# A change to a kernel

A Trainium2 kernel in Tile. Each change is traced through the code before it is run; then its result is given, and at the end why.

## The inputs

From the reference program:

~~~python
kernel_name = 'mk_xattn_seq_d2_seqx_r4_96f1b7'
~~~

The reference program's inputs, by name, type and shape:

~~~text
x: float32 [8, 256, 256]
ctx_1024: float32 [8, 256, 256]
L0_xattn_mmha_wq: float32 [256, 256]
L0_xattn_mmha_wq_b: float32 [256]
L0_xattn_mmha_wk: float32 [256, 256]
L0_xattn_mmha_wk_b: float32 [256]
L0_xattn_mmha_wv: float32 [256, 256]
L0_xattn_mmha_wv_b: float32 [256]
L0_xattn_mmha_wo: float32 [256, 256]
L0_xattn_mmha_wo_b: float32 [256]
L0_xattn_mha_wq: float32 [256, 256]
L0_xattn_mha_wq_b: float32 [256]
L0_xattn_mha_wk: float32 [256, 256]
L0_xattn_mha_wk_b: float32 [256]
L0_xattn_mha_wv: float32 [256, 256]
L0_xattn_mha_wv_b: float32 [256]
L0_xattn_mha_wo: float32 [256, 256]
L0_xattn_mha_wo_b: float32 [256]
L0_xattn_ln1_g: float32 [256]
L0_xattn_ln1_b: float32 [256]
L0_xattn_ln2_g: float32 [256]
L0_xattn_ln2_b: float32 [256]
L0_xattn_ln3_g: float32 [256]
L0_xattn_ln3_b: float32 [256]
L0_xattn_ffn_w1: float32 [256, 1024]
L0_xattn_ffn_b1: float32 [1024]
L0_xattn_ffn_w2: float32 [1024, 256]
L0_xattn_ffn_b2: float32 [256]
L1_xattn_sa_wq: float32 [256, 256]
L1_xattn_sa_bq: float32 [256]
L1_xattn_sa_wk: float32 [256, 256]
L1_xattn_sa_bk: float32 [256]
L1_xattn_sa_wv: float32 [256, 256]
L1_xattn_sa_bv: float32 [256]
L1_xattn_sa_wo: float32 [256, 256]
L1_xattn_sa_bo: float32 [256]
L1_xattn_ca_wq: float32 [256, 256]
L1_xattn_ca_bq: float32 [256]
L1_xattn_ca_wk: float32 [256, 256]
L1_xattn_ca_bk: float32 [256]
L1_xattn_ca_wv: float32 [256, 256]
L1_xattn_ca_bv: float32 [256]
L1_xattn_ca_wo: float32 [256, 256]
L1_xattn_ca_bo: float32 [256]
L1_xattn_ln1_g: float32 [256]
L1_xattn_ln1_b: float32 [256]
L1_xattn_ln2_g: float32 [256]
L1_xattn_ln2_b: float32 [256]
L1_xattn_ln3_g: float32 [256]
L1_xattn_ln3_b: float32 [256]
L1_xattn_router_w: float32 [256, 8]
L1_xattn_router_b: float32 [8]
L1_xattn_e_w1: float32 [8, 256, 1024]
L1_xattn_e_b1: float32 [8, 1024]
L1_xattn_e_w2: float32 [8, 1024, 256]
L1_xattn_e_b2: float32 [8, 256]
~~~

## The kernel

This version passes the check below. Parts that the changes do not touch are left out, as marked.

~~~python
from contextlib import ExitStack
import concourse.bass as bass
import concourse.tile as tile
from concourse import mybir
from concourse.bass import ts
from concourse.masks import make_causal_mask, make_identity
from concourse._compat import with_exitstack
FP = mybir.dt.float32
AF = mybir.ActivationFunctionType
ALU = mybir.AluOpType
AX = mybir.AxisListType
PSUM = bass.MemoryType.PSUM
P = 128
B, S, D = 8, 256, 256
H, DK = 16, 16
NT = S // P
NC = D // P
FF = 1024
NF = FF // P
NE = 8
TILES = B * NT
EPS = 1e-5
MASKED = -1e30
ISQ = 0.25
ATTN = [
# ... lines 26 to 30 left out
V_BQ, V_BK, V_BV = (0, 8, 10, 12), (2, 14, 16, 18), (20, 22, 24, 26)
V_LN, V_B1 = (4, 28, 32, 36, 40), 44
V_FIRST, V_ROWS = 8, 52
LNS = ["L0_xattn_ln1", "L0_xattn_ln2", "L0_xattn_ln3", "L1_xattn_ln1", "L1_xattn_ln2"]
SLOTS_OF = dict(
# ... lines 36 to 39 left out
CAP = B * S
SLOTS = 39 * P
MT = SLOTS // P
ROW = D + 2 * NE
CLEAR = 12
EPS_US = 0.02
PAIR_US = 0.3
TURN_US = {"all": 0.1, "rows": 0.21, "columns": 0.145}
STEP = 0.28
class Value:
    def __init__(self, store, name, shape=None, dtype=FP):
        self.store, self.name, self.shape, self.dtype = store, name, shape, dtype
        self.writers, self.readers = [], []
        self.slot = self.tile = None
        self.left, self.free, self.at = 0, 0.0, 0.0
class Piece:
    __slots__ = "engine busy delay emit deps values half kind batch rank then waits ready done".split()
class Plan:
    def __init__(self, stores):
        self.stores = stores
        self.free = {k: [0.0] * n for k, (n, _) in stores.items()}
        self.pieces = []
        self.batch = 0
        self.under_way = None
    def put(self, value, slot, at):
        value.slot, value.free, value.at = slot, at, at
        self.free[value.store][slot] = None
        self.make(value)
        return value
    def make(self, v):
        if v.tile is None:
            v.tile = self.stores[v.store][1](v)
    def add(self, engine, busy, delay, emit, reads=(), writes=(), changes=(), half=None, deps=(), kind=None):
        w = Piece()
        w.engine, w.busy, w.delay, w.emit, w.half = engine, busy, delay, emit, half
        w.kind = kind or ("all" if half is None else "rows")
        need = list(deps)
        for v in reads:
            need += v.writers
        for v in changes:
            need += v.writers + v.readers
        for v in writes:
            need += v.readers
        for v in reads:
            v.readers.append(w)
        for v in (*writes, *changes):
            v.writers.append(w)
        w.values = list(dict.fromkeys([*reads, *writes, *changes]))
        if self.under_way is not None:
            w.values.append(self.under_way)
        for v in w.values:
            v.left += 1
        w.deps = list(dict.fromkeys(need))
        w.batch = self.batch
        w.then, w.waits, w.done = [], len(w.deps), None
        w.ready = max((v.at for v in w.values), default=0.0)
        for d in w.deps:
            d.then.append(w)
        self.pieces.append(w)
        return w
    def slots_at(self, pieces):
        need = {}
        for v in dict.fromkeys(v for w in pieces for v in w.values):
            if v.slot is None:
                need[v.store] = need.get(v.store, 0) + 1
        at = 0.0
        for store, n in need.items():
            free = sorted(x for x in self.free[store] if x is not None)
            if len(free) < n:
                return None
            at = max(at, free[n - 1])
        return at
# ... lines 112 to 131 left out
        of = {}
# ... lines 133 to 154 left out
            def partner(start, w):
                for at, o in sorted(can, key=lambda c: c[1].rank):
                    if o.half is not None and o.half != w.half and at <= start + PAIR_US:
                        both = self.slots_at([w, o])
                        if both is not None and both <= max(start, at) + 1e-9:
                            return max(start, at), o
                return None
            def rank(c):
                lone = e == "PE" and c[1].half is not None and partner(*c) is None
                return (lone, c[1].rank)
# ... lines 165 to 181 left out
    def issue(self):
        for group in self.order():
            for w in group:
                for v in w.values:
                    self.make(v)
            steps = [w.emit() for w in group]
            if group[0].half is not None:
                for parts in zip(*steps):
                    for part in parts:
                        for step in part:
                            step()
@with_exitstack
def decoder_layers(ctx: ExitStack, tc: tile.TileContext, a: dict, out: bass.AP):
    nc = tc.nc
    const = ctx.enter_context(tc.tile_pool(name="const", bufs=1))
    def ctile(name, shape):
        return const.tile(shape, FP, name=name, tag=name)
    x_in = a["x"].rearrange("b (t p) d -> b p t d", p=P)
    ctx_in = a["ctx_1024"].rearrange("b (t p) d -> b p t d", p=P)
    ident = ctile("ident", [P, P])
    make_identity(nc, ident)
    nhalf = ctile("nhalf", [P, NT])
    nc.gpsimd.memset(nhalf, -0.5)
    between = ctile("between", [1, 1])
    warm = ctile("warm", [1, 1])
    nhalf4 = ctile("nhalf4", [P, 4])
    nc.gpsimd.memset(nhalf4, -0.5)
    f1 = ctile("f1", [P, NC, FF])
    f2 = ctile("f2", [P, NF, D])
    vT = ctile("vT", [P, V_ROWS])
    eb2 = ctile("eb2", [NE, D])
    rw = ctile("rw", [P, NC, NE])
    rb = ctile("rb", [P, NE])
    b1v = ctile("b1v", [P, NF, NE])
    w1_rows = a["L1_xattn_e_w1"].rearrange("e (p c) f -> (e p) (c f)", c=NC)
    w2_rows = a["L1_xattn_e_w2"].rearrange("e (a p j) d -> (e a p) (j d)", p=P, j=2)
    def load_w1(w1, rows):
        nc.sync.dma_start(out=w1.rearrange("p c f -> p (c f)"), in_=w1_rows[rows, :])
    def load_w2(w2, rows):
        nc.sync.dma_start(
            out=w2.rearrange("p (a j) d -> p a (j d)", j=2),
            in_=w2_rows[rows, :].rearrange("(a p) x -> p a x", p=P),
        )
    scatters = []
    xs = tc.dram_tile([NE * CAP + P, ROW], FP, name="xs")
    ys = tc.dram_tile([B * S + P, D], FP, name="ys")
    def tb(name, *shape):
        return ctile(name, [P, *shape])
    def tt(o, x, y, op):
        nc.vector.tensor_tensor(o, x, y, op)
    def count(name, shape, pattern, base=0):
        t = tb(name, *shape)
        nc.gpsimd.iota(
            t, pattern=pattern, base=base, channel_multiplier=0, allow_small_or_imprecise_dtypes=True
        )
        return t
    mine = tb("mine", MT, NE)
    regs = const.tile([P, MT, 2], mybir.dt.int32, name="regs", tag="regs")
    def slot_table(tokens):
        after, begin, end = tb("after", MT, NE), tb("begin", NE), tb("end", NE)
        late, where = tb("late", MT), tb("where", MT, 2)
        def over_mt(t):
            return t.unsqueeze(1).to_broadcast([P, MT, NE])
        def tiles_of():
            more, tiles, cum = tb("more", NE, CAP // P), tb("tiles", NE), tb("cum", NE, NE)
            tt(more, tokens().unsqueeze(2).to_broadcast([P, NE, CAP // P]), steps, ALU.is_gt)
            nc.vector.tensor_reduce(tiles, more, AX.X, ALU.add)
            nc.vector.tensor_scalar(tiles[:, 0:1], tiles[:, 0:1], 1.0, None, ALU.max)
            tt(cum, upto, tiles.unsqueeze(1).to_broadcast([P, NE, NE]), ALU.mult)
            nc.vector.tensor_reduce(end, cum, AX.X, ALU.add)
            tt(begin, end, tiles, ALU.subtract)
        def mine_of():
            nc.vector.tensor_scalar(late, tile_no[:, :, 0], end[:, NE - 1 : NE], None, ALU.is_ge)
            tt(mine, tile_no, over_mt(begin), ALU.is_ge)
            tt(after, tile_no, over_mt(end), ALU.is_ge)
            nc.vector.memset(after[:, :, NE - 1 : NE], 0.0)
            tt(mine, mine, after, ALU.subtract)
        def where_of():
            tt(after, mine, over_mt(e_row), ALU.mult)
            nc.vector.tensor_reduce(where[:, :, 0], after, AX.X, ALU.add)
            nc.vector.scalar_tensor_tensor(begin, begin, -float(P), cap_row, ALU.mult, ALU.add)
            tt(after, mine, over_mt(begin), ALU.mult)
        def regs_of():
            row, gap = tb("row", MT), tb("gap", MT)
            nc.vector.tensor_reduce(row, after, AX.X, ALU.add)
            nc.vector.scalar_tensor_tensor(row, tile_no[:, :, 0], float(P), row, ALU.mult, ALU.add)
            nc.vector.tensor_scalar(gap, row, -1.0, float(NE * CAP), ALU.mult, ALU.add)
            tt(gap, gap, late, ALU.mult)
            tt(where[:, :, 1], row, gap, ALU.add)
            nc.vector.tensor_copy(regs, where)
        return [(1.4, tiles_of), (1.8, mine_of), (1.7, where_of), (1.5, regs_of)]
    def row_tile(pool, name):
        t = pool.tile([P, D], FP, name="r_" + name, tag="r_" + name)
        nc.sync.dma_start(out=t, in_=a[name].partition_broadcast(P))
        return t
    def over_tiles(row, n):
        return row.unsqueeze(1).to_broadcast([P, n, D])
    with ExitStack() as st:
        wpool = st.enter_context(tc.tile_pool(name="wpool", bufs=1))
        stage = st.enter_context(tc.tile_pool(name="stage", bufs=1))
        work = st.enter_context(tc.tile_pool(name="work", bufs=1))
        psum = st.enter_context(tc.tile_pool(name="psum", bufs=1, space=PSUM))
        def wtile(name, shape):
            return wpool.tile(shape, FP, name=name, tag=name)
        def bank_tile(slot, shape, name):
            return psum.tile(shape, FP, name=name, tag=f"bank{slot}")
        def slot_tile(v):
            return work.tile(v.shape, v.dtype, name=v.name, tag=f"{v.store}{v.slot}")
# ... lines 290 to 297 left out
        LOAD_US = 4.2
        clock = [3.0]
        given = {}
        def loaded_by(kb):
            clock[0] += LOAD_US * kb / 1024
            return clock[0]
        def give(name, at):
            given[name] = plan.put(Value("given", name), len(given), at)
        def load_rows(name, src, b):
            v = Value(name, f"{name}_{b}", [P, NT, D])
            plan.put(v, b, loaded_by(256))
            nc.sync.dma_start(out=v.tile, in_=src[b])
            return v
        vrows = stage.tile([V_FIRST, P], FP, name="vrows", tag="vrows")
        vrows2 = stage.tile([V_ROWS - V_FIRST, P], FP, name="vrows2", tag="vrows2")
        def vector_rows(at, n, name):
            t, at = (vrows, at) if at < V_FIRST else (vrows2, at - V_FIRST)
            nc.scalar.dma_start(out=t[at : at + n, :], in_=a[name].rearrange("(c p) -> c p", p=P))
        def ln_vectors(i):
            vector_rows(V_LN[i], NC, LNS[i] + "_g")
            vector_rows(V_LN[i] + 2, NC, LNS[i] + "_b")
# ... lines 319 to 339 left out
        one = wtile("one", [P, 2])
# ... lines 341 to 345 left out
        def key_biases(i):
            for s in range(2):
                nc.vector.tensor_scalar(
                    kbias[:, s, i, :],
                    vT[:, V_BK[i] : V_BK[i] + NC],
                    kmask[:, s : s + 1],
                    one[:, s : s + 1],
                    ALU.mult,
                    ALU.add,
                )
# ... lines 356 to 359 left out
        def load_projections(i):
            names = ATTN[i]
            for k, name in (("k", names[2]), ("q", names[0]), ("v", names[4])):
                aw[i][k] = wtile(f"w{k}{i}", [P, NC, D])
                nc.sync.dma_start(out=aw[i][k], in_=a[name].rearrange("(c p) d -> p c d", p=P))
                give(f"w{k}{i}", loaded_by(256))
        def load_output(i):
            aw[i]["o"] = wtile(f"wo{i}", [P, NC, D])
            nc.sync.dma_start(out=aw[i]["o"], in_=a[ATTN[i][6]].rearrange("(c p) d -> p c d", p=P))
            aw[i]["bo"] = row_tile(wpool, ATTN[i][7])
            give(f"wo{i}", loaded_by(384))
# ... lines 371 to 376 left out
        load_output(1)
        nc.sync.dma_start(out=f1, in_=a["L0_xattn_ffn_w1"].rearrange("(c p) f -> p c f", p=P))
        nc.sync.dma_start(out=f2, in_=a["L0_xattn_ffn_w2"].rearrange("(f p) d -> p f d", p=P))
        give("f1", loaded_by(1024))
        give("f2", loaded_by(1024))
# ... lines 382 to 385 left out
        for i in (1, 2, 3):
            for part in "gb":
                ln_rows[i, part] = row_tile(const if i == 3 else wpool, f"L1_xattn_ln{i}_{part}")
        nc.sync.dma_start(out=rw, in_=a["L1_xattn_router_w"].rearrange("(c p) e -> p c e", p=P))
        nc.sync.dma_start(out=rb, in_=a["L1_xattn_router_b"].partition_broadcast(P))
        nc.sync.dma_start(out=eb2, in_=a["L1_xattn_e_b2"])
        erows = stage.tile([4 * NE, 2 * P], FP, name="erows", tag="erows")
        nc.sync.dma_start(
            out=erows, in_=a["L1_xattn_e_b1"].rearrange("e (a f) -> (e a) f", f=2 * P)
        )
        give("rows", loaded_by(1024))
        xs_blocks = xs.rearrange("(n p) r -> p n r", p=P)
        def clear_slots(part):
            n0, n1 = (CLEAR * part, min(CLEAR * part + CLEAR, NE * CAP // P + 1))
            nc.scalar.dma_start(
                out=xs_blocks[:, n0:n1, :],
                in_=empty.unsqueeze(1).to_broadcast([P, n1 - n0, ROW]),
            )
        cmask = wtile("cmask", [P, 2 * P])
        nc.gpsimd.memset(cmask[:, 0:P], 0.0)
        make_causal_mask(nc, cmask[:, P:], mask_val=MASKED)
        masked = wtile("masked", [P, S])
        for t in m_sp:
            nc.gpsimd.memset(t, 0.0)
        for t in v_sp:
            nc.gpsimd.memset(t, 1.0)
        def numbers(name, shape, pattern, base=0, mult=0):
            t = const.tile(shape, FP, name=name, tag=name)
            nc.gpsimd.iota(
                t,
                pattern=pattern,
                base=base,
                channel_multiplier=mult,
                allow_small_or_imprecise_dtypes=True,
            )
            return t
        rev = numbers("rev", [P, NE], [[-1, NE]], NE)
        first_slot = numbers("first_slot", [P, NE], [[CAP, NE]])
        out_row = numbers("out_row", [P, TILES, 1], [[P, TILES], [0, 1]], 0, 1)
        ones = ctile("ones", [P, P])
        nc.gpsimd.memset(ones, 1.0)
        before = ctile("before", [P, P])
        nc.gpsimd.affine_select(
            out=before,
            in_=ones,
            compare_op=ALU.is_ge,
            fill=0.0,
            base=-1,
            pattern=[[1, P]],
            channel_multiplier=-1,
        )
        empty = stage.tile([P, ROW], FP, name="empty", tag="empty")
        nc.gpsimd.memset(empty, 0.0)
        nc.sync.dma_start(out=ys[B * S :, :], in_=empty[:, 0:D])
        nc.gpsimd.iota(
            empty[:, D + NE : D + NE + 1],
            pattern=[[0, 1]],
            base=B * S,
            channel_multiplier=1,
            allow_small_or_imprecise_dtypes=True,
        )
        steps = count("steps", [NE, CAP // P], [[0, NE], [P, CAP // P]])
        tile_no = count("tile_no", [MT, NE], [[1, MT], [0, NE]])
        upto = count("upto", [NE, NE], [[1, NE], [-1, NE]])
        nc.gpsimd.tensor_scalar(upto, upto, 0.0, None, ALU.is_ge)
        e_row = count("e_row", [NE], [[P, NE]])
        cap_row = count("cap_row", [NE], [[CAP, NE]])
        hot_sum = [const.tile([P, NT + 1, NE], FP, name=f"hs{b}", tag=f"hs{b}") for b in range(B)]
        nc.gpsimd.memset(hot_sum[0][:, 0, :], 0.0)
        add = plan.add
        def bank(name, *shape):
            return Value("bank", name, [P, *shape])
        def pe(n, emit, reads, writes, columns=256, passes=2, **kw):
            busy = n * passes * columns / 256 * 0.2145
            return add("PE", busy, 0.25, emit, reads, writes, **kw)
        def dve(columns, emit, reads=(), writes=(), changes=(), **kw):
            return add("DVE", 0.07 + columns * 0.00104, 0.15, emit, reads, writes, changes, **kw)
        def act(columns, emit, reads=(), writes=(), changes=(), more=0.0, **kw):
            busy = 0.07 + more + columns * 0.00082
            return add("ACT", busy, 0.2, emit, reads, writes, changes, **kw)
        def pool(columns, emit, reads=(), writes=(), changes=(), **kw):
            busy = 0.1 + columns * 0.00228
            return add("POOL", busy, 0.1, emit, reads, writes, changes, **kw)
        def transposed(x, ln=None):
            ps, xT = bank("tps", NC, S), Value("hT", "hT", [P, NC, S])
            def turn():
                for t in range(NT):
                    for c in range(NC):
                        nc.tensor.transpose(
                            ps.tile[:, c, ts(t, P)], x.tile[:, t, ts(c, P)], ident
                        )
            pe(4, turn, [x], [ps], P, 1)
            if ln is None:
                act(2 * S, lambda: nc.scalar.copy(xT.tile, ps.tile), [ps], [xT])
                return xT
            def scaled(c):
                g, b = V_LN[ln] + c, V_LN[ln] + 2 + c
                nc.scalar.activation(
                    xT.tile[:, c, :],
                    ps.tile[:, c, :],
                    AF.Identity,
                    bias=vT[:, b : b + 1],
                    scale=vT[:, g : g + 1],
                )
            for c in range(NC):
                act(S, lambda c=c: scaled(c), [ps, given["first vectors"]], [xT], more=0.17)
            return xT
        def matmuls(ps, pairs):
            for n, (lhsT, rhs) in enumerate(pairs):
                nc.tensor.matmul(ps, lhsT=lhsT, rhs=rhs, start=(n == 0), stop=(n == len(pairs) - 1))
        def attention(i, hT, kvT, xb, causal, y):
# ... lines 497 to 505 left out
                def keys(s):
                    nc.scalar.activation(
                        k[c].tile[:, s, :],
                        ps.tile,
                        AF.Identity,
                        bias=kbias[:, s, i, c : c + 1],
                        scale=kmask[:, s : s + 1],
                    )
# ... lines 514 to 531 left out
            def values(t):
# ... lines 533 to 549 left out
                )
            def rows(j, s, n):
                return slice(32 * j, 32 * j + (32 if s else n))
            def steps(sc, lhsT, rhs, at):
                def step(s, n):
                    nc.tensor.matmul(
                        sc[n].tile[:, at(s), :], lhsT=lhsT(s, n), rhs=rhs(s, n), start=True, stop=True
                    )
                return [[lambda s=s, n=n: step(s, n) for n in range(2)] for s in range(2)]
# ... lines 559 to 563 left out
                        def lhsT(s, n, half=half, qc=qc):
                            return q[c].tile[rows(2 * half + n, s, DK), s, ts(qc, P)]
                        def rhs(s, n, half=half, keys=keys):
                            return k[c].tile[rows(2 * half + n, s, DK), s, 0:keys]
# ... lines 568 to 603 left out
                def turn():
                    for qc in range(NT):
                        nc.tensor.transpose(ps.tile[:, ts(qc, P)], m[c].tile[:, qc, :], ident)
                pe(2, turn, [m[c]], [ps], P, 1)
                def less():
                    for s in range(2):
                        t = q[c].tile[:, s, :]
                        nc.vector.scalar_tensor_tensor(
                            t, ps.tile, one[:, s : s + 1], t, ALU.mult, ALU.add
                        )
# ... lines 614 to 620 left out
                        def lhsT(s, n, half=half, kc=kc):
                            return k[c].tile[rows(2 * half + n, s, DK + 1), s, ts(kc, P)]
                        def rhs(s, n, half=half, q0=q0):
                            return q[c].tile[rows(2 * half + n, s, DK + 1), s, q0:S]
# ... lines 625 to 632 left out
                        def exp(n, half=half, kc=kc, q0=q0, sc=sc):
                            nc.scalar.activation(
                                p.tile[:, kc, 2 * half + n, :, q0:S], sc[n].tile, AF.Exp, scale=ISQ
                            )
# ... lines 637 to 673 left out
                def turn():
                    for qc in range(NT):
                        for s in range(2):
                            nc.tensor.transpose(
                                ps.tile[:, qc, s, :], osum.tile[:, s, ts(qc, P)], ident
                            )
# ... lines 680 to 694 left out
                def turn_back():
                    for t in range(NT):
                        nc.tensor.transpose(back.tile[:, ts(t, P)], o.tile[:, t, :], ident)
# ... lines 698 to 732 left out
        def more_vectors():
            ps = Value("bank", "vps2", [P, V_ROWS - V_FIRST])
            n = V_ROWS - V_FIRST
            pe(1, lambda: nc.tensor.transpose(ps.tile, vrows2, ident[:n, :n]), [given["vectors"]], [ps], P, 1)
            def copy():
                nc.vector.tensor_copy(vT[:, V_FIRST:], ps.tile)
                for i in range(1, 4):
                    key_biases(i)
            return [dve(200, copy, [ps])]
        def expert_biases():
            ps = bank("eps", 2, 4 * NE)
            def turn():
                for j in range(2):
                    nc.tensor.transpose(
                        ps.tile[:, j, :],
                        erows.rearrange("r (p j) -> r j p", j=2)[:, j, :],
                        ident[: 4 * NE, : 4 * NE],
                    )
            pe(1, turn, [given["rows"]], [ps], P, 1)
            def copy():
                for j in range(2):
                    nc.vector.tensor_copy(
                        b1v.rearrange("p (a j) e -> p j e a", j=2)[:, j],
                        ps.tile[:, j, :].rearrange("p (e a) -> p e a", a=4),
                    )
# ... lines 758 to 764 left out
            def widen():
                at = V_BV[i]
                row = vT[:, at : at + NC].unsqueeze(2)
                nc.vector.tensor_copy(wide.tile, row.to_broadcast([P, NC, P]))
# ... lines 769 to 785 left out
        def new_x(name):
            return Value("x", name, [P, NT, D])
        def plus_row(x, row, deps=()):
            xb = Value("xb", "xb", [P, NT, D])
            pool(
                NT * D,
                lambda: nc.gpsimd.tensor_tensor(xb.tile, x.tile, over_tiles(row, NT), ALU.add),
                [x],
                [xb],
                deps=deps,
            )
            return xb
        def gain_and_bias(hn, v, gain, bias, part=slice(None), deps=()):
            pool(
                NT * D,
# ... lines 801 to 814 left out
        def normal(x):
            st, hn = Value("st", "st", [P, NT, 9]), Value("hn", "hn", [P, NT, D])
            def stats(t):
                nc.vector.bn_stats(st.tile[:, t, 0:6], x.tile[:, t, :])
                nc.vector.bn_aggr(st.tile[:, t, 6:8], st.tile[:, t, 0:6])
            def apply(t):
                nc.vector.tensor_scalar(
                    hn.tile[:, t, :],
                    x.tile[:, t, :],
                    st.tile[:, t, 6:7],
                    st.tile[:, t, 8:9],
                    ALU.subtract,
                    ALU.mult,
                )
# ... lines 829 to 848 left out
            def relu(n, ps):
                at = V_B1 + n
                bias = vT[:, at : at + 1]
                if n % 2:
                    nc.vector.tensor_scalar(f.tile[:, n, :], ps.tile, bias, 0.0, ALU.add, ALU.max)
                else:
                    nc.scalar.activation(f.tile[:, n, :], ps.tile, AF.Relu, bias=bias)
# ... lines 856 to 886 left out
        def route(b, xT, rows):
            logits = bank("lg_ps", NT, NE)
            def score():
                for t in range(NT):
                    matmuls(
                        logits.tile[:, t, :],
                        [(xT.tile[:, c, ts(t, P)], rw[:, c, :]) for c in range(NC)],
                    )
            pe(4, score, [xT], [logits], 96)
            names = "pw key pw2 both slot".split()
            rt = Value("rt", "rt", [P, NT, 5 * NE + 4 * NE + 9])
            def field(name):
                if name in names:
                    return rt.tile[:, :, NE * names.index(name) : NE * names.index(name) + NE]
                if name in ("hot", "picked"):
                    at = 5 * NE + (name == "picked") * 2 * NE
                    return rt.tile[:, :, at : at + 2 * NE].rearrange("p t (k e) -> p t k e", e=NE)
                at = 9 * NE + ["top", "m0", "m1", "at", "", "g", ""].index(name)
                n = 2 if name in ("at", "g") else 1
                return rt.tile[:, :, at : at + n]
            def wide(t):
                return t.to_broadcast([P, NT, NE])
            def over(t):
                return t.unsqueeze(1).to_broadcast([P, NT, NE])
            def tt(o, x, y, op):
                return dve(
                    16, lambda: nc.vector.tensor_tensor(o(), x(), y(), op), changes=[rt]
                )
            def F(name):
                return lambda: field(name)
            def W(name):
                return lambda: wide(field(name))
            def reduce(o, x, op):
                dve(
                    16, lambda: nc.vector.tensor_reduce(field(o), x(), AX.X, op), changes=[rt]
                )
            def hot(n):
                return lambda: field("hot")[:, :, n, :]
            dve(
# ... lines 926 to 936 left out
            def pick(p, n):
                m = f"m{n}"
                reduce(m, F(p), ALU.max)
                tt(F("key"), F(p), W(m), ALU.is_equal)
                tt(F("key"), F("key"), lambda: over(rev), ALU.mult)
                reduce("top", F("key"), ALU.max)
                tt(hot(n), F("key"), W("top"), ALU.is_equal)
# ... lines 944 to 963 left out
            if b + 1 < B:
                last = dve(
                    16,
                    lambda: nc.vector.tensor_copy(hot_sum[b + 1][:, 0, :], hs[:, NT, :]),
                    deps=[last],
                )
            routed[:] = [last]
            rank = bank("rank_ps", NT, NE)
            def count():
                matmuls(rank.tile, [(before, field("both")), (ones, hs[:, 0:NT, :])])
            pe(2, count, [rt], [rank], 128, deps=routed)
            dve(
                16,
                lambda: nc.vector.tensor_tensor(field("slot"), rank.tile, over(first_slot), ALU.add),
                [rank],
                changes=[rt],
            )
            tt(
                F("picked"),
                F("hot"),
                lambda: field("slot").unsqueeze(2).to_broadcast([P, NT, 2, NE]),
                ALU.mult,
            )
            reduce("at", F("picked"), ALU.add)
            to = Value("to", "to", [P, NT, 2], mybir.dt.uint32)
            dve(16, lambda: nc.vector.tensor_copy(to.tile, field("at")), [rt], [to])
            def g(n):
                return lambda: field("g")[:, :, n : n + 1]
            tt(g(1), F("m1"), F("m0"), ALU.subtract)
            act(16, lambda: nc.scalar.activation(g(1)(), g(1)(), AF.Exp), changes=[rt])
            dve(
                16,
                lambda: nc.vector.tensor_scalar(g(0)(), g(1)(), 1.0, None, ALU.add),
                changes=[rt],
            )
            dve(16, lambda: nc.vector.reciprocal(g(0)(), g(0)()), changes=[rt])
            tt(g(1), g(1), g(0), ALU.mult)
            tt(
                F("picked"),
                F("hot"),
                lambda: field("g").unsqueeze(3).to_broadcast([P, NT, 2, NE]),
                ALU.mult,
            )
            comb = lambda: rows.tile[:, :, D : D + NE]
            dve(
                16,
                lambda: nc.vector.tensor_tensor(
                    comb(), field("picked")[:, :, 0, :], field("picked")[:, :, 1, :], ALU.add
                ),
                [rt],
                [rows],
            )
            last_row = dve(
                16,
                lambda: nc.vector.tensor_copy(
                    rows.tile[:, :, D + NE :],
                    wide(out_row[:, b * NT : (b + 1) * NT, :]),
                ),
                [],
                [rows],
            )
            def scatter(t, n):
                ins = nc.gpsimd.indirect_dma_start(
                    out=xs[:, :],
                    out_offset=bass.IndirectOffsetOnAxis(ap=to.tile[:, t, n : n + 1], axis=0),
                    in_=rows.tile[:, t, :],
                    in_offset=None,
                )
                tc.declare_no_dep(ins.ins, group="rows", reason="no two tokens share a slot")
                tc.add_to_no_dep_group("rows", ins.ins)
                scatters.append(ins.ins)
                nc.gpsimd.memset(between, 0.0)
            for t in range(NT):
                for n in range(2):
                    add("POOL", 1.0, 2.0, lambda t=t, n=n: scatter(t, n), [rows, to])
            cps = Value("bank", "cT_ps", [NE, NT, P])
            combT = Value("combT", "combT", [NE, NT, P])
            def turn():
                for t in range(NT):
                    nc.tensor.transpose(cps.tile[:, t, :], comb()[:, t, :], ident)
            pe(2, turn, [rows], [cps], P, 1)
            dve(2 * P, lambda: nc.vector.tensor_copy(combT.tile, cps.tile), [cps], [combT])
            ps = bank("b2_ps", NT, D)
            def biases():
                for t in range(NT):
                    matmuls(ps.tile[:, t, :], [(combT.tile[:, t, :], eb2)])
            pe(2, biases, [combT], [ps])
            y = Value("y", "y", [P, NT, D])
            dve(
                NT * D,
                lambda: nc.vector.tensor_tensor(y.tile, ps.tile, rows.tile[:, :, 0:D], ALU.add),
                [ps, rows],
                [y],
            )
            to_y = ys[b * S : (b + 1) * S, :].rearrange("(t p) d -> p t d", p=P)
            add("SP", 0.1, 3.0, lambda: nc.sync.dma_start(out=to_y, in_=y.tile), [y])
            return last_row
        vectors = None
        routed = []
        to_clear = list(range(-(-(NE * CAP // P + 1) // CLEAR)))
        for b in range(B):
            plan.batch, plan.under_way = b, None
            if b in loaded:
                x, cin = loaded[b]
            else:
                x, cin = Value("xin", f"x_{b}", [P, NT, D]), Value("cin", f"c_{b}", [P, NT, D])
                for v, src in ((x, x_in[b]), (cin, ctx_in[b])):
                    add(
                        "SP",
                        0.1,
                        3.0,
                        lambda v=v, src=src: nc.sync.dma_start(out=v.tile, in_=src),
                        writes=[v],
                    )
            plan.under_way = Value("batch", "")
            cps, cT = bank("c_ps", NC, S), Value("cT", "cT", [P, NC, S])
            def turn(cin=cin, cps=cps):
                for t in range(NT):
                    for c in range(NC):
                        nc.tensor.transpose(
                            cps.tile[:, c, ts(t, P)], cin.tile[:, t, ts(c, P)], ident
                        )
            pe(4, turn, [cin], [cps], P, 1)
            act(2 * S, lambda cT=cT, cps=cps: nc.scalar.copy(cT.tile, cps.tile), [cps], [cT])
            for i in range(2):
                hT = transposed(normal(x), i)
                if vectors is None:
                    vectors = more_vectors()
                xb = plus_row(x, aw[i]["bo"], folded(i))
                x = new_x(f"x{i + 1}")
                attention(i, hT, cT if i else hT, xb, i == 0, x)
            if b < 2:
                last = plan.pieces[-1]
                for _ in range(6):
                    if to_clear:
                        part = to_clear.pop(0)
                        last = add(
                            "ACT", 0.1, 6.0, lambda part=part: clear_slots(part), deps=[last]
                        )
            xb = plus_row(x, fb2)
            hT = transposed(normal(x), 2)
            x = new_x("x3")
            feed_forward(hT, xb, x)
            xb = plus_row(x, aw[2]["bo"], folded(2))
            hT = transposed(x)
            x = new_x("x4")
            attention(2, hT, hT, xb, True, x)
            hn = normal(x)
            xb = Value("xb", "xb", [P, NT, D])
            gain_and_bias(hn, xb, ln_rows[1, "g"], ln_rows[1, "b"], deps=folded(3))
            hT = transposed(hn, 3)
            x = new_x("x6")
            attention(3, hT, cT, xb, False, x)
            hn = normal(x)
            rows = Value("rows", "rows", [P, NT, ROW])
            gain_and_bias(hn, rows, ln_rows[2, "g"], ln_rows[2, "b"], slice(0, D))
            last = route(b, transposed(hn, 4), rows)
            if b == 0:
                expert_biases()
        ps = bank("n_ps", NE)
        def tokens():
            nc.tensor.matmul(ps.tile, lhsT=ones, rhs=hot_sum[B - 1][:, NT, :], start=True, stop=True)
        pe(1, tokens, [], [ps], 16, deps=routed)
        for us, part in slot_table(lambda: ps.tile):
            last = add("DVE", us, 0.1, part, [ps], deps=[last])
        plan.under_way = None
        add("SP", 0.1, 3.0, lambda: load_w1(f1, slice(0, P)), deps=ffn)
        add("SP", 0.1, 3.0, lambda: load_w2(f2, slice(0, 4 * P)), deps=ffn)
        with tc.manual_schedule():
            plan.issue()
        nc.scalar.activation(warm, ident[0:1, 0:1], AF.Gelu)
    moe_w = ctx.enter_context(tc.tile_pool(name="moe_w", bufs=4))
    slots = ctx.enter_context(tc.tile_pool(name="slots", bufs=4))
    fin = ctx.enter_context(tc.tile_pool(name="fin", bufs=2))
    ps_x = ctx.enter_context(tc.tile_pool(name="ps_x", bufs=2, space=PSUM))
    ps_h = ctx.enter_context(tc.tile_pool(name="ps_h", bufs=4, space=PSUM))
    ps_y = ctx.enter_context(tc.tile_pool(name="ps_y", bufs=2, space=PSUM))
    def fetch(i):
        sr = nc.sync.value_load(regs[0:1, i, 1:2], min_val=0, max_val=NE * CAP) if i else 0
        xg = slots.tile([P, ROW], FP, name="xg", tag="xg")
        ins = nc.sync.dma_start(out=xg, in_=xs[bass.ds(sr, P), :])
        if i == 0:
            w1, w2 = f1, f2
            for scatter in scatters:
                tc.add_manual_dep(
                    ins.ins,
                    scatter.name,
                    mybir.DependencyInfo(mybir.DependencyClass.Sync, mybir.DependencyReason.DATA),
                    reason="rows of all tokens",
                )
        else:
            er = nc.sync.value_load(regs[0:1, i, 0:1], min_val=0, max_val=(NE - 1) * P)
            w1 = moe_w.tile([P, NC, FF], FP, name="w1", tag="w1")
            load_w1(w1, bass.ds(er, P))
            w2 = moe_w.tile([P, NF, D], FP, name="w2", tag="w2")
            load_w2(w2, bass.ds(er * 4, 4 * P))
        xp = ps_x.tile([P, NC, P], FP, name="xp", tag="x")
        xgc = xg[:, 0:D].rearrange("s (p c) -> s c p", c=NC)
        for c in range(NC):
            nc.tensor.transpose(xp[:, c, :], xgc[:, c, :], ident)
        xT = slots.tile([P, NC, P], FP, name="xT", tag="xT")
        nc.vector.tensor_copy(xT, xp)
        bsel = slots.tile([P, NF, NE], FP, name="bsel", tag="bsel")
        tt(bsel, b1v, mine[:, i, :].unsqueeze(1).to_broadcast([P, NF, NE]), ALU.mult)
        b1 = slots.tile([P, NF], FP, name="b1", tag="b1")
        nc.vector.tensor_reduce(b1, bsel, AX.X, ALU.add)
        sel = slots.tile([P, NE], FP, name="sel", tag="sel")
        tt(sel, xg[:, D : D + NE], mine[:, i, :], ALU.mult)
        gd = slots.tile([P, 1], FP, name="gd", tag="gd")
        nc.vector.tensor_reduce(gd, sel, AX.X, ALU.add)
        to = slots.tile([P, 1], mybir.dt.uint32, name="to_y", tag="to_y")
        nc.vector.tensor_copy(to, xg[:, D + NE : D + NE + 1])
        return w1, w2, xT, b1, gd, to
    def first(t):
        w1, w2, xT, b1, gd, to = t
        h = slots.tile([P, NF, P], FP, name="h", tag="h")
        cols = w1.rearrange("p c (a q j) -> p c a j q", q=P, j=2)
        for half in range(2):
            hp = ps_h.tile([P, NF // 2, P], FP, name="hp", tag="h")
            for fi in range(NF // 2):
                f = half * (NF // 2) + fi
                for c in range(NC):
                    nc.tensor.matmul(
                        hp[:, fi, :],
                        lhsT=cols[:, c, f // 2, f % 2, :],
                        rhs=xT[:, c, :],
                        start=(c == 0),
                        stop=(c == NC - 1),
                    )
            for fi in range(NF // 2):
                f = half * (NF // 2) + fi
                nc.scalar.activation(h[:, f, :], hp[:, fi, :], AF.Gelu, bias=b1[:, f : f + 1])
        return h
    def second(t, h):
        w1, w2, xT, b1, gd, to = t
        yp = ps_y.tile([P, D], FP, name="yp", tag="y")
        for f in range(NF):
            nc.tensor.matmul(yp, lhsT=h[:, f, :], rhs=w2[:, f, :], start=(f == 0), stop=(f == NF - 1))
        yo = slots.tile([P, D], FP, name="yo", tag="yo")
        nc.vector.tensor_scalar(yo, yp, gd[:, 0:1], None, ALU.mult)
        nc.gpsimd.indirect_dma_start(
            out=ys[:, :],
            out_offset=bass.IndirectOffsetOnAxis(ap=to, axis=0),
            in_=yo,
            in_offset=None,
            compute_op=ALU.add,
        )
    with tc.manual_schedule(engines={mybir.EngineType.PE}):
        ahead = [fetch(0)]
        last = None
        for i in range(MT):
            t = ahead.pop(0)
            h = first(t)
            for n in (1, 2):
                if i + n < MT and len(ahead) < n:
                    ahead.append(fetch(i + n))
            if last is not None:
                second(*last)
            last = (t, h)
        second(*last)
    QT, NQ = 4, TILES // 4
    HT = QT // 2
    ys_rows = ys[: B * S, :].rearrange("(q p t) d -> q p t d", p=P, t=QT)
    out_rows = out.rearrange("b s d -> (b s) d").rearrange("(q p t) d -> q p t d", p=P, t=QT)
    def fin_tiles(name, *shape):
        return [fin.tile([P, QT, *shape], FP, name=name, tag=name, bufs=NQ) for _ in range(NQ)]
    y, o = fin_tiles("y_fin", D), fin_tiles("o_fin", D)
    st, mv, rs = fin_tiles("f_st", 6), fin_tiles("f_mv", 2), fin_tiles("f_rs", 2)
    halves = [slice(0, HT), slice(HT, QT)]
    def measure(q):
        for t in range(QT):
            nc.vector.bn_stats(st[q][:, t, :], y[q][:, t, :])
        for t in range(QT):
            nc.vector.bn_aggr(mv[q][:, t, :], st[q][:, t, :])
        nc.vector.tensor_scalar(rs[q][:, :, 0], mv[q][:, :, 1], EPS, None, ALU.add)
        nc.gpsimd.tensor_tensor(rs[q][:, :, 0], rs[q][:, :, 0], nhalf4, ALU.pow)
    def normal_of(q):
        nc.vector.scalar_tensor_tensor(
            rs[q][:, :, 1], mv[q][:, :, 0], -1.0, rs[q][:, :, 0], ALU.mult, ALU.mult
        )
        for t in range(QT):
            nc.scalar.activation(
                o[q][:, t, :],
                y[q][:, t, :],
                AF.Identity,
                bias=rs[q][:, t, 1:2],
                scale=rs[q][:, t, 0:1],
            )
    def gain(q, part):
        tt(o[q][:, part, :], o[q][:, part, :], over_tiles(ln_rows[3, "g"], HT), ALU.mult)
    def bias(q, part, engine):
        t = o[q][:, part, :]
        engine.tensor_tensor(t, t, over_tiles(ln_rows[3, "b"], HT), ALU.add)
        nc.sync.dma_start(out=out_rows[q][:, part, :], in_=t)
    for q in range(NQ):
        for n, part in enumerate(halves):
            (nc.scalar if n else nc.sync).dma_start(out=y[q][:, part, :], in_=ys_rows[q][:, part, :])
    last = NQ - 1
    with tc.manual_schedule():
        measure(0)
        for q in range(NQ):
            if q < last:
                measure(q + 1)
            normal_of(q)
            for n, part in enumerate(halves):
                gain(q, part)
                bias(q, part, nc.vector if q == last and n else nc.gpsimd)
def kernel(**inputs):
    import numpy as _np
    import concourse.bacc as _bacc
    from concourse.bass_utils import run_bass_kernel_spmd as _run
    nc = _bacc.Bacc("TRN2", target_bir_lowering=False, num_devices=1)
    arrays, args = {}, {}
    for name, value in inputs.items():
        v = _np.ascontiguousarray(value)
        arrays[f"in_{name}"] = v
        args[name] = nc.dram_tensor(
            f"in_{name}", v.shape, mybir.dt.from_np(v.dtype), kind="ExternalInput"
        ).ap()
    out = nc.dram_tensor("out_0", (B, S, D), FP, kind="ExternalOutput").ap()
# ... lines 1284 to 1288 left out
~~~

## The check

Each version is built for the chip and then run in the instruction-level simulator with its race detector on. The run must end, and the outputs must be finite and agree with the reference within bounds. A version can fail by a data race, a semaphore race, a deadlock, NaN or inf, wrong values, a read of memory that it has not written, or a refusal by the build. The simulator fills memory that was never written with NaN and refuses most reads of bytes that still belong to an earlier tile. Tile gives a tile its slot at its first write; tiles of one tag take their slots in the order in which the code first writes them, while other ready work may be reordered; a deadlock over slots is found when the kernel is built.

## Change 1, to the kernel above

~~~diff
--- before.py
+++ after.py
@@ -224,7 +224,7 @@
         )
     scatters = []
     xs = tc.dram_tile([NE * CAP + P, ROW], FP, name="xs")
-    ys = tc.dram_tile([B * S + P, D], FP, name="ys")
+    ys = tc.dram_tile([2 * B * S + P, D], FP, name="ys")
     def tb(name, *shape):
         return ctile(name, [P, *shape])
     def tt(o, x, y, op):
@@ -401,6 +401,11 @@
                 out=xs_blocks[:, n0:n1, :],
                 in_=empty.unsqueeze(1).to_broadcast([P, n1 - n0, ROW]),
             )
+        def clear_second():
+            nc.scalar.dma_start(
+                out=ys[B * S : 2 * B * S, :].rearrange("(n p) d -> p n d", p=P),
+                in_=empty[:, 0:D].unsqueeze(1).to_broadcast([P, TILES, D]),
+            )
         cmask = wtile("cmask", [P, 2 * P])
         nc.gpsimd.memset(cmask[:, 0:P], 0.0)
         make_causal_mask(nc, cmask[:, P:], mask_val=MASKED)
@@ -436,11 +441,11 @@
         )
         empty = stage.tile([P, ROW], FP, name="empty", tag="empty")
         nc.gpsimd.memset(empty, 0.0)
-        nc.sync.dma_start(out=ys[B * S :, :], in_=empty[:, 0:D])
+        nc.sync.dma_start(out=ys[2 * B * S :, :], in_=empty[:, 0:D])
         nc.gpsimd.iota(
-            empty[:, D + NE : D + NE + 1],
-            pattern=[[0, 1]],
-            base=B * S,
+            empty[:, D + NE :],
+            pattern=[[0, NE]],
+            base=2 * B * S,
             channel_multiplier=1,
             allow_small_or_imprecise_dtypes=True,
         )
@@ -1005,7 +1010,7 @@
                 ALU.mult,
             )
             comb = lambda: rows.tile[:, :, D : D + NE]
-            dve(
+            row_done = dve(
                 16,
                 lambda: nc.vector.tensor_tensor(
                     comb(), field("picked")[:, :, 0, :], field("picked")[:, :, 1, :], ALU.add
@@ -1013,13 +1018,17 @@
                 [rt],
                 [rows],
             )
-            last_row = dve(
+            dve(
                 16,
-                lambda: nc.vector.tensor_copy(
+                lambda: nc.vector.scalar_tensor_tensor(
                     rows.tile[:, :, D + NE :],
+                    field("hot")[:, :, 1, :],
+                    float(B * S),
                     wide(out_row[:, b * NT : (b + 1) * NT, :]),
+                    ALU.mult,
+                    ALU.add,
                 ),
-                [],
+                [rt],
                 [rows],
             )
             def scatter(t, n):
@@ -1057,7 +1066,7 @@
             )
             to_y = ys[b * S : (b + 1) * S, :].rearrange("(t p) d -> p t d", p=P)
             add("SP", 0.1, 3.0, lambda: nc.sync.dma_start(out=to_y, in_=y.tile), [y])
-            return last_row
+            return row_done
         vectors = None
         routed = []
         to_clear = list(range(-(-(NE * CAP // P + 1) // CLEAR)))
@@ -1094,6 +1103,8 @@
                 attention(i, hT, cT if i else hT, xb, i == 0, x)
             if b < 2:
                 last = plan.pieces[-1]
+                if b == 0:
+                    last = add("ACT", 0.1, 6.0, clear_second, deps=[last])
                 for _ in range(6):
                     if to_clear:
                         part = to_clear.pop(0)
@@ -1132,25 +1143,29 @@
         with tc.manual_schedule():
             plan.issue()
         nc.scalar.activation(warm, ident[0:1, 0:1], AF.Gelu)
+    small = ctx.enter_context(tc.tile_pool(name="small", bufs=10))
+    slots = ctx.enter_context(tc.tile_pool(name="slots", bufs=4))
     moe_w = ctx.enter_context(tc.tile_pool(name="moe_w", bufs=4))
-    slots = ctx.enter_context(tc.tile_pool(name="slots", bufs=4))
     fin = ctx.enter_context(tc.tile_pool(name="fin", bufs=2))
     ps_x = ctx.enter_context(tc.tile_pool(name="ps_x", bufs=2, space=PSUM))
     ps_h = ctx.enter_context(tc.tile_pool(name="ps_h", bufs=4, space=PSUM))
     ps_y = ctx.enter_context(tc.tile_pool(name="ps_y", bufs=2, space=PSUM))
+    adds = []
+    def after(ins, writes, reason):
+        for w in writes:
+            tc.add_manual_dep(
+                ins.ins,
+                w.name,
+                mybir.DependencyInfo(mybir.DependencyClass.Sync, mybir.DependencyReason.DATA),
+                reason=reason,
+            )
     def fetch(i):
         sr = nc.sync.value_load(regs[0:1, i, 1:2], min_val=0, max_val=NE * CAP) if i else 0
         xg = slots.tile([P, ROW], FP, name="xg", tag="xg")
         ins = nc.sync.dma_start(out=xg, in_=xs[bass.ds(sr, P), :])
         if i == 0:
             w1, w2 = f1, f2
-            for scatter in scatters:
-                tc.add_manual_dep(
-                    ins.ins,
-                    scatter.name,
-                    mybir.DependencyInfo(mybir.DependencyClass.Sync, mybir.DependencyReason.DATA),
-                    reason="rows of all tokens",
-                )
+            after(ins, scatters, "rows of all tokens")
         else:
             er = nc.sync.value_load(regs[0:1, i, 0:1], min_val=0, max_val=(NE - 1) * P)
             w1 = moe_w.tile([P, NC, FF], FP, name="w1", tag="w1")
@@ -1163,19 +1178,24 @@
             nc.tensor.transpose(xp[:, c, :], xgc[:, c, :], ident)
         xT = slots.tile([P, NC, P], FP, name="xT", tag="xT")
         nc.vector.tensor_copy(xT, xp)
-        bsel = slots.tile([P, NF, NE], FP, name="bsel", tag="bsel")
+        bsel = small.tile([P, NF, NE], FP, name="bsel", tag="bsel")
         tt(bsel, b1v, mine[:, i, :].unsqueeze(1).to_broadcast([P, NF, NE]), ALU.mult)
-        b1 = slots.tile([P, NF], FP, name="b1", tag="b1")
+        b1 = small.tile([P, NF], FP, name="b1", tag="b1")
         nc.vector.tensor_reduce(b1, bsel, AX.X, ALU.add)
-        sel = slots.tile([P, NE], FP, name="sel", tag="sel")
-        tt(sel, xg[:, D : D + NE], mine[:, i, :], ALU.mult)
-        gd = slots.tile([P, 1], FP, name="gd", tag="gd")
-        nc.vector.tensor_reduce(gd, sel, AX.X, ALU.add)
-        to = slots.tile([P, 1], mybir.dt.uint32, name="to_y", tag="to_y")
-        nc.vector.tensor_copy(to, xg[:, D + NE : D + NE + 1])
-        return w1, w2, xT, b1, gd, to
+        sel = small.tile([P, 2, NE], FP, name="sel", tag="sel")
+        tt(
+            sel,
+            xg[:, D:].rearrange("p (k e) -> p k e", e=NE),
+            mine[:, i, :].unsqueeze(1).to_broadcast([P, 2, NE]),
+            ALU.mult,
+        )
+        gt = small.tile([P, 2], FP, name="gt", tag="gt")
+        nc.vector.tensor_reduce(gt, sel, AX.X, ALU.add)
+        to = small.tile([P, 1], mybir.dt.uint32, name="to_y", tag="to_y")
+        nc.vector.tensor_copy(to, gt[:, 1:2])
+        return w1, w2, xT, b1, gt, to
     def first(t):
-        w1, w2, xT, b1, gd, to = t
+        w1, w2, xT, b1, gt, to = t
         h = slots.tile([P, NF, P], FP, name="h", tag="h")
         cols = w1.rearrange("p c (a q j) -> p c a j q", q=P, j=2)
         for half in range(2):
@@ -1195,19 +1215,22 @@
                 nc.scalar.activation(h[:, f, :], hp[:, fi, :], AF.Gelu, bias=b1[:, f : f + 1])
         return h
     def second(t, h):
-        w1, w2, xT, b1, gd, to = t
+        w1, w2, xT, b1, gt, to = t
         yp = ps_y.tile([P, D], FP, name="yp", tag="y")
         for f in range(NF):
             nc.tensor.matmul(yp, lhsT=h[:, f, :], rhs=w2[:, f, :], start=(f == 0), stop=(f == NF - 1))
-        yo = slots.tile([P, D], FP, name="yo", tag="yo")
-        nc.vector.tensor_scalar(yo, yp, gd[:, 0:1], None, ALU.mult)
-        nc.gpsimd.indirect_dma_start(
+        yo = small.tile([P, D], FP, name="yo", tag="yo")
+        nc.vector.tensor_scalar(yo, yp, gt[:, 0:1], None, ALU.mult)
+        ins = nc.gpsimd.indirect_dma_start(
             out=ys[:, :],
             out_offset=bass.IndirectOffsetOnAxis(ap=to, axis=0),
             in_=yo,
             in_offset=None,
             compute_op=ALU.add,
         )
+        tc.declare_no_dep(ins.ins, group="outputs", reason="no two slots of tokens share a row")
+        tc.add_to_no_dep_group("outputs", ins.ins)
+        adds.append(ins.ins)
     with tc.manual_schedule(engines={mybir.EngineType.PE}):
         ahead = [fetch(0)]
         last = None
@@ -1223,16 +1246,29 @@
         second(*last)
     QT, NQ = 4, TILES // 4
     HT = QT // 2
-    ys_rows = ys[: B * S, :].rearrange("(q p t) d -> q p t d", p=P, t=QT)
-    out_rows = out.rearrange("b s d -> (b s) d").rearrange("(q p t) d -> q p t d", p=P, t=QT)
+    def rows_by_four(t):
+        return t.rearrange("(q p t) d -> q p t d", p=P, t=QT)
+    ys_rows = [rows_by_four(ys[n * B * S : (n + 1) * B * S, :]) for n in range(2)]
+    out_rows = rows_by_four(out.rearrange("b s d -> (b s) d"))
     def fin_tiles(name, *shape):
         return [fin.tile([P, QT, *shape], FP, name=name, tag=name, bufs=NQ) for _ in range(NQ)]
-    y, o = fin_tiles("y_fin", D), fin_tiles("o_fin", D)
+    y, y2, o = fin_tiles("y_fin", D), fin_tiles("y2_fin", D), fin_tiles("o_fin", D)
     st, mv, rs = fin_tiles("f_st", 6), fin_tiles("f_mv", 2), fin_tiles("f_rs", 2)
     halves = [slice(0, HT), slice(HT, QT)]
+    sums = {}
+    def both(q):
+        for n in range(2):
+            ps = sums[q, n] = ps_h.tile([P, HT, D], FP, name="both", tag="h")
+            for t in range(HT):
+                pairs = [(ident, x[q][:, HT * n + t, :]) for x in (y, y2)]
+                for k, (lhsT, rhs) in enumerate(pairs):
+                    nc.tensor.matmul(ps[:, t, :], lhsT=lhsT, rhs=rhs, start=(k == 0), stop=(k == 1))
+    def row(q, t):
+        return sums[q, t // HT][:, t % HT, :]
+    def stats(q, tiles):
+        for t in tiles:
+            nc.vector.bn_stats(st[q][:, t, :], row(q, t))
     def measure(q):
-        for t in range(QT):
-            nc.vector.bn_stats(st[q][:, t, :], y[q][:, t, :])
         for t in range(QT):
             nc.vector.bn_aggr(mv[q][:, t, :], st[q][:, t, :])
         nc.vector.tensor_scalar(rs[q][:, :, 0], mv[q][:, :, 1], EPS, None, ALU.add)
@@ -1244,7 +1280,7 @@
         for t in range(QT):
             nc.scalar.activation(
                 o[q][:, t, :],
-                y[q][:, t, :],
+                row(q, t),
                 AF.Identity,
                 bias=rs[q][:, t, 1:2],
                 scale=rs[q][:, t, 0:1],
@@ -1256,15 +1292,23 @@
         engine.tensor_tensor(t, t, over_tiles(ln_rows[3, "b"], HT), ALU.add)
         nc.sync.dma_start(out=out_rows[q][:, part, :], in_=t)
     for q in range(NQ):
-        for n, part in enumerate(halves):
-            (nc.scalar if n else nc.sync).dma_start(out=y[q][:, part, :], in_=ys_rows[q][:, part, :])
+        for queue, t, src in ((nc.sync, y, ys_rows[0]), (nc.scalar, y2, ys_rows[1])):
+            ins = queue.dma_start(out=t[q], in_=src[q])
+            if q == 0:
+                after(ins, adds, "rows of all experts")
     last = NQ - 1
     with tc.manual_schedule():
+        both(0)
+        stats(0, range(QT))
         measure(0)
         for q in range(NQ):
             if q < last:
+                both(q + 1)
+                stats(q + 1, range(QT - 1))
+            normal_of(q)
+            if q < last:
+                stats(q + 1, [QT - 1])
                 measure(q + 1)
-            normal_of(q)
             for n, part in enumerate(halves):
                 gain(q, part)
                 bias(q, part, nc.vector if q == last and n else nc.gpsimd)
~~~

### Trace

1. Hunks, in order.
- `ys` grows to `[2*B*S + P, D]`, 4224 rows.
- `clear_second`: ACT DMA from `empty[:, 0:D]` to `ys` rows 2048..4095.
- Dump rows move to 4096..4223; the iota fills `empty[:, D+NE:]` (8 columns) with 4096 + p.
- `route`: `rows[:, :, D+NE:]` becomes `hot[1]*2048 + out_row`; `route` returns `row_done`.
- Batch 0 adds the piece `clear_second`.
- New pool `small` (bufs 10); lists `adds`, helper `after`.
- `fetch`: `sel` is `[P,2,NE]`, `gt` is `[P,2]`, `to` comes from `gt[:, 1:2]`.
- `second`: the accumulating scatter joins no-dep group "outputs".
- Tail: `y2` tiles, `both` sums `y` and `y2` into `ps_h` tag "h"; `stats` and `normal_of` read PSUM.
- Final loads wait on `adds` for q = 0; the schedule is reordered.

The bodies of `order`, `normal`, `gain_and_bias` and the middle of `route` are left out and are not guessed at.

2. Row index of a real token. `out_row` for batch b, tile t, partition p is `(2b+t)*128 + p`, 0..2047. `field("hot")[:, :, 1, :]` is one-hot at the second expert. Column `D+NE+e` holds `out_row + 2048` for the second expert and `out_row` elsewhere. The operands are SBUF, `[P,NT,NE]` each, with an immediate scalar. The piece reads `[rt]`, so it follows the writers of `hot`, and `scatter` reads `[rows, to]`, so it follows this piece. In `fetch`, `mine[:, i, :]` selects the slot tile's expert: `gt[:,0]` is the gate, `gt[:,1]` is r or r + 2048, exact in fp32. Token 5 with experts 3 then 6 goes to row 5 from expert 3 and row 2053 from expert 6. Real tokens therefore never share a row between two slot tiles.

3. Is `mine` one-hot for every tile, late ones included? `tt(mine, tile_no, over_mt(begin), ALU.is_ge)` minus `after`, with `memset(after[:, :, NE-1:NE], 0.0)`. For a tile at or past `end[7]`, both terms are 1 for e < 7, and e = 7 gives 1 − 0. On the other tiles an expert with no tiles has begin = end and gives 0. So exactly one column is selected, and an empty slot yields `gt[:,1]` = 4096 + p, at most 4223, inside `ys`. All eight columns are written by the new iota, so the product meets no NaN.

4. Who writes each region of `ys` before the adds read it? Rows 0..2047: `dma_start(out=to_y, in_=y.tile)`. Rows 2048..4095: `clear_second`, 16 blocks of 128 rows, source a broadcast of zeros from `memset(empty, 0.0)`; `empty` is bound by the time `plan.issue()` calls it. Rows 4096..4223: the SP DMA. None of these writers is in the "outputs" group, so their tracked dependency to the adds on `ys[:, :]` stays. No unwritten read arises here.

5. Empty slots. Which adds touch the dump rows? Each token takes two slots, 2 × 2048 = 4096 filled slots, at least 32 tiles. `MT` = 39 tiles hold 39 × 128 = 4992 slots, so 896 are empty on any input. One tile has at most 128 empty slots, so at least 7 tiles have some. A slot is empty when its `xs` row still holds `empty` from `clear_slots`, and its target is 4096 + p by partition.
- An expert with n tokens, n not a multiple of 128, has a last tile whose partitions n mod 128..127 are empty; partition 127 is among them.
- A late tile gets `where[:, :, 1]` = `NE*CAP` through `gap * late`, reads block 128 of `xs`, and all 128 partitions are empty.

Every tile with an empty slot thus has partition 127 empty, and at least 7 of the 39 indirect DMAs read-modify-write row 4223 of `ys`.

6. What orders those DMAs against each other? Before the change, each add wrote `ys[:, :]` with a tracked dependency on the one before. Now `tc.declare_no_dep(ins.ins, group="outputs", ...)` and `tc.add_to_no_dep_group` remove it. The stated reason covers "slots of tokens" only, and step 5 shows empty slots sharing rows. Remaining indirect order: the GpSimd DMAs share eight completion semaphores in turn, and each waits for the previous DMA on its semaphore, so add i+8 waits for add i; the 10 slots of `yo` order nothing closer, and those of `to_y`, written in `fetch` ahead of `second`, may order some adds that are fewer than 8 apart. With 7 or more such tiles among indices 0..38, gaps of 8 or more between all would need an index of at least 48, so two lie fewer than 8 apart and get no wait from a shared semaphore. In `scatter` a `nc.gpsimd.memset(between, 0.0)` follows each DMA; in `second` nothing is placed between the adds on the GpSimd queue. The Trainium skill, "DMA: Bandwidth & Descriptors", states that two DMAs through the same engine and queue are not ordered, and that an accumulating DMA beside another access of the same bytes needs a wait on the earlier DMA's semaphore. Likely no such wait is left between these two adds. The values added are `yp * 0` and the rows are never read into `out`, so the result is unharmed, but two unordered writes hit the same DRAM bytes. This is likely a data race on every input.

7. Final loads. `after(ins, adds, ...)` is applied for q = 0 on both queues. A Sync dependency makes the SP and ACT sequencers wait before issuing; the loads for q = 1..3 are written later on the same queues. `y` and `y2` have one tag each, and tiles of one tag are first written in the order of the code, so on each queue these loads stay behind the load for q = 0 and its waits, although `with tc.manual_schedule()` starts only after the loop.

8. PSUM tag "h", 4 slots, `[P, 2, 256]` fp32 = 2 KiB, one bank each. `both(0)` takes two, `both(1)` two more. `both(2)` at q = 1 needs those of q = 0, freed by `normal_of(0)` at q = 0; `both(3)` needs those freed by `normal_of(1)`. No slot cycle. Within a bank, group t = 0 ends (`stop=(k == 1)`) before `start` of t = 1, which clears bits and leaves data. `ident` as `lhsT` gives y + y2. VectorE `bn_stats` and ScalarE `activation` read the same tile, and `normal_of(q)` depends on `rs[q]`, computed from all four `stats` of q. `stats(q+1, [QT-1])` precedes `measure(q+1)`, so `st` is complete.

9. Space per partition. `moe_w` 4 × 16 KiB = 64 KiB; `fin` 3 × 4 × 4 KiB = 48 KiB plus small statistics; `slots` 4 × (1088 + 1024 + 4096) B, about 24 KiB; `small` about 10 × 1.5 KiB = 15 KiB; `const` about 16 KiB for `f1`, `f2` plus roughly 12 KiB. The total is near 180 KiB, under the roughly 208 KiB usable. PSUM stays at 2 + 4 + 2 banks.

10. `route` now returns `row_done`; it only chains the `slot_table` pieces, whose data dependency is `[ps]` from `tokens`, itself on `routed`.

11. Weighing. The build should go through, and indices, initial writes and sums check out. The first fault expected is in the expert loop: accumulating scatters of different slot tiles write the same dump rows of `ys`, row 4223 at least, with their mutual dependency declared away. The loads of step 7 rank second. The forecast is a data race on DRAM.

Verdict before the run: it fails with a data race (chance of passing: 30 in 100).

### Result

The version failed with a data race.

~~~text
RaceCondition: Single-core race (core 0)
READ(ys_79) without proper synchronization with prior op WRITE(ys_79) that updates DMASW3_49 to 80, but this READ only waited on DMASW3_49 >= 64. Both are SDMA packets (numbered per (queue, engine) ring, over the whole run, in the order their producers registered them): prior is packet #35 on SWDGE queue 0 (qPoolDynamic) engine 8; current is packet #38 on SWDGE queue 0 (qPoolDynamic) engine 8: same ring (engine 8), but no packet from #35 up to (not including) #38 carries DMB, and a bit on the later packet itself orders nothing before it. Remedy: DMB on the earlier packet (or one between them)  [cut]
Prior Instruction I-11039 :  PL DMACopy wait:S[DVE_49]>=1933 out=[dt.float32@ys_79_set:[[256, 4224], [1, 256]]] in=[dt.float32@yo_11035_set:[[256, 128], [1, 256]], dt.uint32@to_y_10784_set:[[1, 128], [1, 1]], R[Pool_last_index_11037]] queue=qPoolDynamic mode=Copy oob_is_err=True cce_op=AluOpType.add single_packet=False ant_dge_precooked=False  update:S[DMASW3_49]+=16
Current Instruction I-11279 :  PL DMACopy wait:S[DVE_49]>=1954 out=[dt.float32@ys_79_set:[[256, 4224], [1, 256]]] in=[dt.float32@yo_11275_set:[[256, 128], [1, 256]], dt.uint32@to_y_11024_set:[[1, 128], [1, 1]], R[Pool_last_index_11277]] queue=qPoolDynamic mode=Copy oob_is_err=True cce_op=AluOpType.add single_packet=False ant_dge_precooked=False  update:S[DMASW6_49]+=16
~~~

## Trying a fix

Steps 5 and 6 found this. I-11039 and I-11279 are accumulating scatters into `ys_79`; the second waited only for `DMASW3_49` >= 64, while the first raises it to 80. Packets #35 and #38 of engine 8 are therefore unordered on the shared dump rows. The message is cut after its remedy.

~~~diff
--- before.py
+++ after.py
@@ -225,5 +225,5 @@
     scatters = []
     xs = tc.dram_tile([NE * CAP + P, ROW], FP, name="xs")
-    ys = tc.dram_tile([2 * B * S + P, D], FP, name="ys")
+    ys = tc.dram_tile([2 * B * S + MT * P, D], FP, name="ys")
     def tb(name, *shape):
         return ctile(name, [P, *shape])
@@ -404,6 +404,6 @@
         def clear_second():
             nc.scalar.dma_start(
-                out=ys[B * S : 2 * B * S, :].rearrange("(n p) d -> p n d", p=P),
-                in_=empty[:, 0:D].unsqueeze(1).to_broadcast([P, TILES, D]),
+                out=ys[B * S :, :].rearrange("(n p) d -> p n d", p=P),
+                in_=empty[:, 0:D].unsqueeze(1).to_broadcast([P, TILES + MT, D]),
             )
         cmask = wtile("cmask", [P, 2 * P])
@@ -442,5 +442,4 @@
         empty = stage.tile([P, ROW], FP, name="empty", tag="empty")
         nc.gpsimd.memset(empty, 0.0)
-        nc.sync.dma_start(out=ys[2 * B * S :, :], in_=empty[:, 0:D])
         nc.gpsimd.iota(
             empty[:, D + NE :],
@@ -1192,4 +1191,9 @@
         gt = small.tile([P, 2], FP, name="gt", tag="gt")
         nc.vector.tensor_reduce(gt, sel, AX.X, ALU.add)
+        off = small.tile([P, 1], FP, name="off", tag="off")
+        nc.vector.tensor_scalar(
+            off, gt[:, 1:2], float(2 * B * S), float(P * i), ALU.is_ge, ALU.mult
+        )
+        tt(gt[:, 1:2], gt[:, 1:2], off, ALU.add)
         to = small.tile([P, 1], mybir.dt.uint32, name="to_y", tag="to_y")
         nc.vector.tensor_copy(to, gt[:, 1:2])
@@ -1295,6 +1299,5 @@
         for queue, t, src in ((nc.sync, y, ys_rows[0]), (nc.scalar, y2, ys_rows[1])):
             ins = queue.dma_start(out=t[q], in_=src[q])
-            if q == 0:
-                after(ins, adds, "rows of all experts")
+            after(ins, adds, "rows of all experts")
     last = NQ - 1
     with tc.manual_schedule():
~~~

An empty slot of tile i now goes to row 4096 + 128 * i + p, at most 9087, so no two of the 39 adds share a row; real indices, at most 4095, stay. `clear_second` zeroes all 55 blocks from row 2048. `off` takes about 320 B more per partition. Every final load now depends on all adds, which closes step 7. The larger clear and a fault so far hidden among the manual dependencies remain as modest risks. Chance of passing: 82 in 100.

The patched version passed the check.

The run confirms the cure for the check: separate dump rows leave the adds free to overlap, and no report remains. The price is a larger `ys`, a longer clear on the ACT queue and two more VectorE instructions per `fetch`. The added dependencies of the final loads for q = 1..3 may be order that is not needed. The patched version was not run on a chip.

## Why change 1 failed

The rule is in the Trainium skill, "DMA: Bandwidth & Descriptors": an accumulate must wait for the semaphore of an earlier DMA on the same bytes, since one queue does not order the two. Before the change the tracked dependency on `ys` ordered the adds, so sharing dump rows was safe. The patch keeps the declaration and makes it true. A chip would lose only zero addends in rows never loaded for `out` (not run).

On a chip. Only the checker objects to this; by the code and the pages no harm to the result on a chip follows (not run).

The trace in hindsight. The forecast of a data race was right. Steps 5 and 6 decided it. The message names no row; that the shared dump rows were at fault is borne out by the patched version, which separates them and draws no report.

Steps 2 and 5 rested partly on left-out lines of `route` (`hot`, the ranks), step 4 on Tile's tracking, and step 9 guessed part of `const`. The passing run settles steps 8 and 9 for the build.

No race in the loads of step 7 was reported. The first run reported only the two adds, and the patched version adds the dependencies for q = 1..3 together with the new rows.

To carry over. When a change declares accumulating scatters independent of each other, list every destination index across all of them, padding and empty slots included. A dump row shared between DMAs was safe only while the removed dependency ordered them.
